# A change to a kernel

A Trainium2 kernel in raw Bass. Each change is traced through the code before it is run; then its result is given, and at the end why.

## The inputs

From the reference program:

~~~python
kernel_name = 'mk_xattn_ffn_d1_seqx_r2_3bbf11'
~~~

The reference program's inputs, by name, type and shape:

~~~text
x: float32 [8, 512, 512]
ctx_1024: float32 [8, 512, 512]
mask_BxS2_bf1: bool [8, 512]
L0_xattn_Wq: float32 [512, 512]
L0_xattn_bq: float32 [512]
L0_xattn_Wk: float32 [512, 512]
L0_xattn_bk: float32 [512]
L0_xattn_Wv: float32 [512, 512]
L0_xattn_bv: float32 [512]
L0_xattn_Wo: float32 [512, 512]
L0_xattn_bo: float32 [512]
L0_ffn_Ws: float32 [512, 8]
L0_ffn_bs: float32 [8]
L0_ffn_W1: float32 [8, 512, 2048]
L0_ffn_b1: float32 [8, 2048]
L0_ffn_W2: float32 [8, 2048, 512]
L0_ffn_b2: float32 [8, 512]
~~~

## The kernel

This version passes the check below. Parts that the changes do not touch are left out, as marked.

~~~python
from contextlib import ExitStack
import concourse.bass as bass
from concourse import mybir
F32 = mybir.dt.float32
F32R = mybir.dt.float32r
BF16 = mybir.dt.bfloat16
F16 = mybir.dt.float16
I32 = mybir.dt.int32
U8 = mybir.dt.uint8
ALU = mybir.AluOpType
ACT = mybir.ActivationFunctionType
AX = mybir.AxisListType
P = 128
QUAD = 32
BANK = 512
MASKED = 2.0 ** 100
class Sem:
    def __init__(self, ctx, nc, name):
        self.sem = ctx.enter_context(nc.semaphore(name))
        self.count = 0
class Queues:
    def __init__(self):
        self.steps = {"pe": [], "act": [], "dve": [], "pool": [], "sp": []}
    def put(self, engine, waits, run, done=None, by=1):
        if done is not None:
            done.count += by
        self.steps[engine].append((list(waits), run, done, by))
        return None if done is None else (done, done.count)
    def emit(self, engine, handle):
        reached = {}
        for waits, run, done, by in self.steps[engine]:
            for sem, value in waits:
                if reached.get(id(sem), 0) < value:
                    handle.wait_ge(sem.sem, value)
                    reached[id(sem)] = value
            last = run(handle)
            if done is not None:
                last.then_inc(done.sem, by)
def attention_moe_kernel(nc, x, ctx_in, mask, Wq, bq, Wk, bk, Wv, bv, Wo, bo,
                         Ws, bs, W1, b1, W2, b2, out, hn_rows, mask_rows):
    B, S, D = x.shape
    SK = ctx_in.shape[1]
    E = Ws.shape[1]
    F = W1.shape[2]
    DH = QUAD
    H = D // DH
    N = B * S
    K = N // E
    DC = D // P
    TB = S // P
    KT = SK // P
    NT = N // P
    HG = P // DH
    GB = H // HG
    NG = B * GB
    SCALE = float(DH) ** -0.5
    EPS = 1e-5
    ROW = hn_rows.shape[1]
# ... lines 59 to 63 left out
    put = q.put
    with ExitStack() as top:
        def sem(name):
            return Sem(top, nc, name)
        def sb(scope, name, shape, dt=F32):
            return scope.enter_context(nc.sbuf_tensor(name, shape, dt))
        NGEN = 6
        ps_att = top.enter_context(nc.psum_tensor("ps_att", [P, BANK], F32))
        ps_den = top.enter_context(nc.psum_tensor("ps_den", [P, BANK], F32))
        ps_gen = [top.enter_context(nc.psum_tensor(f"ps_gen{i}", [P, BANK], F32)) for i in range(NGEN)]
        ident = sb(top, "ident", [P, P])
        probs = sb(top, "probs", [P, NT, E])
        s_const = sem("s_const")
        s_bias_in = sem("s_bias_in")
        put("pool", [], lambda e: e.memset(ident[:, :], 0.0), s_const)
        t_zero = (s_const, s_const.count)
        t_ident = put("pool", [t_zero], lambda e: e.affine_select(
            out=ident[:, :], in_=ident[:, :], compare_op=ALU.not_equal, fill=1.0, base=0,
            pattern=[[-1, P]], channel_multiplier=1), s_const)
        gen_free = [[] for _ in range(NGEN)]
        gen_order = list(range(NGEN))
        deferred = []
        def flush():
            while deferred:
                deferred.pop(0)()
        gen_open = set()
        gen_late = set()
        def take_bank():
            i = next(k for k in gen_order if k not in gen_open)
            gen_order.remove(i)
            gen_order.append(i)
            if i in gen_late:
                flush()
            waits, gen_free[i] = gen_free[i], []
            return i, waits
        s_gen = sem("s_gen")
        s_ev_act = sem("s_ev_act")
        s_ev_dve = sem("s_ev_dve")
        def raw(ap):
            return ap.bitcast(F32)
        def three(psum, pairs, e):
            n = len(pairs)
            for i, ((wh, wl), (mh, ml)) in enumerate(pairs):
                e.matmul(psum, lhsT=wh, rhs=mh, start=(i == 0), stop=False)
                e.matmul(psum, lhsT=wh, rhs=ml, start=False, stop=False)
                last = e.matmul(psum, lhsT=wl, rhs=mh, start=False, stop=(i == n - 1))
            return last
        NX = 4
        s_hn_store = [sem(f"s_hn_store{i}") for i in range(NX)]
        s_probs_store = sem("s_probs_store")
        s_x1_store = [sem(f"s_x1_store{i}") for i in range(NX)]
        t_x1_all, t_hn_all = [], []
        with ExitStack() as p1:
            w_hi = {w: sb(p1, f"w{w}_hi", [P, DC, D], F32R) for w in "qkvo"}
            w_lo = {w: sb(p1, f"w{w}_lo", [P, DC, D], F32R) for w in "qkvo"}
            ws_sb = sb(p1, "ws_sb", [P, DC, QUAD])
            bs_b = sb(p1, "bs_b", [P, E])
            bo_b = sb(p1, "bo_b", [P, D])
            ones = sb(p1, "ones", [P, QUAD])
            bias_cols = sb(p1, "bias_cols", [P, 3 * DC])
            half = sb(p1, "half", [P, 1])
            keep_scale = sb(p1, "keep_scale", [P, B])
            xT = [sb(p1, f"xT_{k}", [P, DC, S], F32R) for k in ("hi", "lo")]
            cT = [sb(p1, f"cT_{k}", [P, DC, SK], F32R) for k in ("hi", "lo")]
            qk = {(w, k): sb(p1, f"{w}T_{k}", [P, S], F32R) for w in "qk" for k in ("hi", "lo")}
            NST = 3
            kst = [sb(p1, f"kst{i}", [P, HG, SK], F32R) for i in range(NST)]
            qst = [sb(p1, f"qst{i}", [P, HG, S], F32R) for i in range(NST)]
            ROW_MASK, ROWS_MAX, ROWS_ALL = 3 * DH, 3 * DH + 1, 3 * DH + 3
            v_sb = sb(p1, "v_sb", [P, KT, D])
            NP_ = 6
            p_ring = [sb(p1, f"p_ring{i}", [P, S]) for i in range(NP_)]
            x_in = [sb(p1, f"x_in{i}", [P, D]) for i in range(NX)]
            maxes = sb(p1, "maxes", [P, HG * TB])
            nmax = [sb(p1, f"nmax_{k}", [HG * TB, P], F32R) for k in ("hi", "lo")]
            rden = sb(p1, "rden", [P, S])
            att_n = sb(p1, "att_n", [P, S])
            oT = [sb(p1, f"oT_{k}", [P, GB, S], F32R) for k in ("hi", "lo")]
            hnT = sb(p1, "hnT", [P, DC, P])
            stat = [sb(p1, f"stat{i}", [P, 6]) for i in range(2)]
            mv = [sb(p1, f"mv{i}", [P, 2]) for i in range(2)]
            rstd = [sb(p1, f"rstd{i}", [P, 1]) for i in range(2)]
            rt_max = sb(p1, "rt_max", [P, TB])
            rt_sum = sb(p1, "rt_sum", [P, TB])
            ones_b = hnT[0:B, 0, :]
            mask_u8 = hnT[0:B, 1, :].bitcast(U8)
            bias_rows = hnT[0:3 * DC, 2, :]
            mask_neg = rden[0:B, :]
            x_in_free = [[] for _ in range(NX)]
            s_x_in = [sem(f"s_x_in{i}") for i in range(NX)]
            x_turn = [0]
            t_xT_read, t_cT_read = [], []
            s_ln = sem("s_ln")
            s_rs = sem("s_rs")
            s_norm = sem("s_norm")
            ln_turn = [0]
            ln_free = [[], []]
            def layernorm(src, dst, t_src, dst_free, then):
                i = ln_turn[0] % 2
                ln_turn[0] += 1
                t = put("dve", t_src + ln_free[i], lambda e: e.bn_stats(stat[i][:, :], src), s_ln)
                t_mv = put("dve", [t], lambda e: e.bn_aggr(mv[i][:, :], stat[i][:, :]), s_ln)
                t = put("dve", [t_mv], lambda e: e.tensor_scalar(rstd[i][:, :], mv[i][:, 1:2], EPS, None, ALU.add), s_ln)
                t = put("pool", [t, t_ws0], lambda e: e.tensor_tensor(rstd[i][:, :], rstd[i][:, :], half[:, :], ALU.pow), s_rs)
                def normalise():
                    tn = put("dve", [t] + dst_free(), lambda e: e.tensor_scalar(
                        dst, src, mv[i][:, 0:1], rstd[i][:, 0:1], ALU.subtract, ALU.mult), s_norm)
                    ln_free[i] = [tn]
                    then(tn)
                return normalise
            def store_split(bank, dst, view, bias, t_full, waits, stored, lo_waits=()):
                if bias is None:
                    t_hi = put("act", [t_full] + waits, lambda e: e.activation(dst[0], view, ACT.Copy), s_ev_act)
                else:
                    t_hi = put("act", [t_full, t_bias] + waits, lambda e: e.activation(
                        dst[0], view, ACT.Identity, bias=bias), s_ev_act)
                def lo():
                    w = [t_full, t_hi, *lo_waits] + waits
                    if bias is None:
                        t_lo = put("dve", w, lambda e: e.tensor_tensor(dst[1], view, raw(dst[0]), ALU.subtract), s_ev_dve)
                    else:
                        t_lo = put("dve", w, lambda e: e.scalar_tensor_tensor(
                            dst[1], view, bias, raw(dst[0]), ALU.add, ALU.subtract), s_ev_dve)
                    gen_free[bank] = [t_hi, t_lo]
                    gen_late.discard(bank)
                    stored(t_hi, t_lo)
                gen_late.add(bank)
                deferred.append(lo)
            t_tr = {}
            loaded = {}
            s_first_in = [sem(f"s_first_in{i}") for i in range(NX)]
            def load_tile(kind, b, t):
                engine, sems = ("sp", s_first_in) if b == 0 else ("pool", s_x_in)
                slot = x_turn[0] % NX
                x_turn[0] += 1
                src = (x_tok if kind == "x" else ctx_tok)[(b * TB + t) * P:(b * TB + t + 1) * P, :]
                tk = put(engine, x_in_free[slot], lambda e: e.dma_start(x_in[slot][:, :], src), sems[slot], 16)
                loaded[kind, b, t] = (slot, tk)
            def normalise_tile(b, t):
                slot, tk = loaded["x", b, t]
                deferred.append(layernorm(x_in[slot][:, :], x_in[slot][:, :], [tk], lambda: [],
                                          lambda tn: loaded.update({("x", b, t): (slot, tn)})))
            def transpose_tile(kind, b, t):
                slot, tk = loaded[kind, b, t]
                dst = xT if kind == "x" else cT
                bank, free = take_bank()
                def run(e):
                    for c in range(DC):
                        last = e.transpose(ps_gen[bank][:, c * P:(c + 1) * P], x_in[slot][:, c * P:(c + 1) * P], ident[:, :])
                    return last
                tf = put("pe", free + [tk, t_ident], run, s_gen)
                x_in_free[slot] = [tf]
                view = ps_gen[bank][:, :].rearrange("p (c t) -> p c t", c=DC)
                cols = [d[:, :, t * P:(t + 1) * P] for d in dst]
                old = t_xT_read if kind == "x" else t_cT_read
                store_split(bank, cols, view, None, tf, list(old),
                            lambda t_hi, t_lo: t_tr.setdefault((kind, b), []).extend([t_hi, t_lo]))
            put("pool", [], lambda e: e.memset(ones[:, :], 1.0), s_const)
            put("pool", [], lambda e: e.memset(half[:, :], -0.5), s_const)
            for i in range(NST):
                put("pool", [(s_const, s_const.count)], lambda e, i=i: e.memset(raw(kst[i][ROW_MASK:P, :, :]), 1.0), s_const)
                put("pool", [(s_const, s_const.count)], lambda e, i=i: e.memset(raw(qst[i][ROW_MASK:P, :, :]), 1.0), s_const)
            t_const = (s_const, s_const.count)
            s_w_in = [sem(f"s_w_in{i}") for i in range(NP_)]
            s_w_hi, s_w_lo = sem("s_w_hi"), sem("s_w_lo")
            stage_free = [[] for _ in range(NP_)]
            t_w, staged = {}, [0]
            def split_weight(w, c, stage, t_in):
                t_hi = put("act", [t_in], lambda e: e.activation(w_hi[w][:, c, :], stage[:, :], ACT.Copy), s_w_hi)
                t_lo = put("dve", [t_in, t_hi], lambda e: e.tensor_tensor(
                    w_lo[w][:, c, :], stage[:, :], raw(w_hi[w][:, c, :]), ALU.subtract), s_w_lo)
                t_w[w] = [t_hi, t_lo]
                return [t_hi, t_lo]
            def load_weight(w, src):
                def chunk(c):
                    slot = staged[0] % NP_
                    staged[0] += 1
                    t_in = put("sp", stage_free[slot], lambda e: e.dma_start(
                        p_ring[slot][:, :], src[c * P:(c + 1) * P, :]), s_w_in[slot], 16)
                    def split():
                        stage_free[slot] = split_weight(w, c, p_ring[slot], t_in)
                    return split
                return [chunk(c) for c in range(DC)]
            def load_wo(c):
                slot = x_turn[0] % NX
                x_turn[0] += 1
                t_in = put("pool", x_in_free[slot], lambda e: e.dma_start(
                    x_in[slot][:, :], Wo[c * P:(c + 1) * P, :]), s_x_in[slot], 16)
                wo_steps.append(lambda: x_in_free.__setitem__(slot, split_weight("o", c, x_in[slot], t_in)))
            wo_steps = []
            for t in range(TB):
                load_tile("c", 0, t)
            wk_steps = load_weight("k", Wk)
            for t in range(TB):
                transpose_tile("c", 0, t)
                flush()
                wk_steps[t]()
            put("sp", [], lambda e: e.dma_start(ws_sb[:, :, 0:E], Ws.rearrange("(c p) n -> p c n", p=P)), s_bias_in, 16)
            put("sp", [], lambda e: e.dma_start(bs_b[:, :], bs.rearrange("(a n) -> a n", a=1).to_broadcast([P, E])), s_bias_in, 16)
            put("sp", [], lambda e: e.dma_start(bo_b[:, :], bo.rearrange("(a n) -> a n", a=1).to_broadcast([P, D])), s_bias_in, 16)
            for n, v in enumerate((bq, bk, bv)):
                put("sp", [], lambda e, n=n, v=v: e.dma_start(
                    bias_rows[n * DC:(n + 1) * DC, :], v.rearrange("(c p) -> c p", p=P)), s_bias_in, 16)
            put("sp", [], lambda e: e.dma_start(mask_u8, mask), s_bias_in, 16)
            t_bias_in = (s_bias_in, s_bias_in.count)
            for t in range(TB):
                load_tile("x", 0, t)
            t_ws0 = put("pool", [t_const], lambda e: e.memset(ws_sb[:, :, E:QUAD], 0.0), s_const)
            s_mask = sem("s_mask")
            t = put("dve", [t_bias_in], lambda e: e.tensor_scalar(
                mask_neg, mask_u8, 1.0, MASKED, ALU.subtract, ALU.mult), s_mask)
            s_mask_store = sem("s_mask_store")
            t_mask = put("sp", [t], lambda e: e.dma_start(raw(mask_rows), mask_neg), s_mask_store, 16)
            mask_any = sb(p1, "mask_any", [B, 1])
            mask_diag = sb(p1, "mask_diag", [B, B])
            s_any = sem("s_any")
            t_ones_b = put("dve", [], lambda e: e.memset(ones_b, SCALE), s_any)
            t_any = put("dve", [t_bias_in], lambda e: e.reduce_max(mask_any[:, :], mask_u8, AX.X), s_any)
            t_any = put("dve", [t_any, t_ident], lambda e: e.tensor_scalar(
                mask_diag[:, :], ident[0:B, 0:B], mask_any[:, 0:1], None, ALU.mult), s_any)
            bank, free = take_bank()
            t = put("pe", free + [t_any, t_ones_b], lambda e, bank=bank: e.matmul(
                ps_gen[bank][:, 0:B], lhsT=ones_b, rhs=mask_diag[:, :], start=True, stop=True), s_gen)
            t_keep = put("dve", [t], lambda e, bank=bank: e.tensor_copy(keep_scale[:, :], ps_gen[bank][:, 0:B]), s_ev_dve)
            gen_free[bank] = [t_keep]
            bank, free = take_bank()
            t = put("pe", free + [t_bias_in, t_ident], lambda e, bank=bank: e.transpose(
                ps_gen[bank][:, 0:3 * DC], bias_rows, ident[0:3 * DC, 0:3 * DC]), s_gen)
            t_bias = put("dve", [t], lambda e, bank=bank: e.tensor_copy(bias_cols[:, :], ps_gen[bank][:, 0:3 * DC]), s_ev_dve)
            gen_free[bank] = [t_bias]
            wq_steps = load_weight("q", Wq)
            for t in range(TB):
                normalise_tile(0, t)
                flush()
                transpose_tile("x", 0, t)
                wq_steps[t]()
            flush()
            v_free = []
            t_v = {}
            def project_v(b, t):
                bank, free = take_bank()
                cols = slice(t * P, (t + 1) * P)
                tf = put("pe", free + t_tr["c", b] + t_w["v"], lambda e: three(
                    ps_gen[bank][:, :], [((cT[0][:, c, cols], cT[1][:, c, cols]),
                                          (w_hi["v"][:, c, :], w_lo["v"][:, c, :])) for c in range(DC)], e), s_gen)
                t_cT_read[:] = [tf]
                tv = put("act", [tf] + v_free, lambda e: e.activation(v_sb[:, t, :], ps_gen[bank][:, :], ACT.Copy), s_ev_act)
                gen_free[bank] = [tv]
                t_v[b] = tv
            s_stack = [{w: sem(f"s_stack_{w}{i}") for w in "qk"} for i in range(NST)]
            s_mask_row = [sem(f"s_mask_row{i}") for i in range(NST)]
            mask_of, t_mask_row = [None] * NST, [None] * NST
            stack_free = [[] for _ in range(NST)]
            t_stack = {}
            qk_free = {(w, k): [] for w in "qk" for k in ("hi", "lo")}
            s_stack_lo = [{w: sem(f"s_stack_lo_{w}{i}") for w in "qk"} for i in range(NST)]
            def project_qk(w, g):
                b, c4 = divmod(g, GB)
                k = g % NST
                src = xT if w == "q" else cT
                dst = qst[k] if w == "q" else kst[k]
                cols = slice(c4 * P, (c4 + 1) * P)
                held = {}
                def begin():
                    held["bank"], free = take_bank()
                    gen_open.add(held["bank"])
                    return free
                def finish(tf):
                    bank = held["bank"]
                    gen_open.discard(bank)
                    gen_order.remove(bank)
                    gen_order.append(bank)
                    (t_xT_read if w == "q" else t_cT_read)[:] = [tf]
                    n = ("q", "k").index(w) * DC + c4
                    store_split(bank, [qk[w, "hi"][:, :], qk[w, "lo"][:, :]], ps_gen[bank][:, :],
                                bias_cols[:, n:n + 1], tf, qk_free[w, "hi"], stack, qk_free[w, "lo"])
                def stack(*parts):
                    order = ("hi", "lo", "hi") if w == "q" else ("hi", "hi", "lo")
                    sems = {"hi": s_stack[k][w], "lo": s_stack_lo[k][w]}
                    for part in ("hi", "lo"):
                        for h in range(HG):
                            for r in range(3):
                                if order[r] != part:
                                    continue
                                put("pool" if w == "k" else "sp", [parts[("hi", "lo").index(part)], t_const] + stack_free[k],
                                    lambda e, h=h, r=r, part=part: e.dma_start(
                                        raw(dst[r * DH:(r + 1) * DH, h, :]), raw(qk[w, part][h * DH:(h + 1) * DH, :])), sems[part], 16)
                    t_hi_out, t_lo_out = [(sm, sm.count) for sm in sems.values()]
                    qk_free[w, "hi"], qk_free[w, "lo"] = [t_hi_out, parts[1]], [t_lo_out]
                    if w == "k" and mask_of[k] != b:
                        mask_of[k] = b
                        src_m = raw(mask_rows[b:b + 1, :]).rearrange("p (a n) -> p a n", a=1).to_broadcast([1, HG, SK])
                        t_mask_row[k] = put("sp", [t_mask, t_const] + stack_free[k], lambda e: e.dma_start(
                            raw(kst[k][ROW_MASK:ROW_MASK + 1, :, :]), src_m), s_mask_row[k], 16)
                    if w == "k":
                        t_stack["mask", g] = t_mask_row[k]
                    t_stack[w, g] = [t_hi_out, t_lo_out]
                def part(i):
                    free = begin() if i == 0 else []
                    wh, wl = w_hi[w][:, i, cols], w_lo[w][:, i, cols]
                    mh, ml = src[0][:, i, :], src[1][:, i, :]
                    psum = ps_gen[held["bank"]][:, :]
                    def run(e):
                        e.matmul(psum, lhsT=wh, rhs=mh, start=(i == 0), stop=False)
                        e.matmul(psum, lhsT=wh, rhs=ml, start=False, stop=False)
                        return e.matmul(psum, lhsT=wl, rhs=mh, start=False, stop=(i == DC - 1))
                    tiles = t_tr["x" if w == "q" else "c", b]
                    assert len(tiles) == 2 * TB
                    waits = free + tiles + t_w[w] if i == 0 else []
                    tf = put("pe", waits, run, s_gen)
                    if i == DC - 1:
                        finish(tf)
                return [lambda i=i: part(i) for i in range(DC)]
            s_max = sem("s_max")
            s_maxrow = [sem(f"s_maxrow{i}") for i in range(NST)]
            t_maxrow = {}
            maxes_free, nmax_free = [], []
            last_max = [None]
            def row_max(g, h, t):
                bank, free = take_bank()
                ks, qs = kst[g % NST], qst[g % NST]
                tf = put("pe", free + t_stack["q", g] + t_stack["k", g] + [t_stack["mask", g]], lambda e: e.matmul(
                    ps_gen[bank][:, :], lhsT=qs[0:ROWS_MAX, h, t * P:(t + 1) * P], rhs=ks[0:ROWS_MAX, h, :],
                    start=True, stop=True), s_gen)
                col = h * TB + t
                tm = put("dve", [tf] + maxes_free, lambda e: e.reduce_max(maxes[:, col:col + 1], ps_gen[bank][:, :], AX.X), s_max)
                gen_free[bank] = [tm]
                last_max[0] = (tf, tm)
            def max_rows(g):
                tf, tm = last_max[0]
                bank, free = take_bank()
                tt = put("pe", free + [tm, t_ident], lambda e: e.transpose(
                    ps_gen[bank][0:HG * TB, 0:P], maxes[:, :], ident[:, :]), s_gen)
                maxes_free[:] = [tt]
                view = ps_gen[bank][0:HG * TB, 0:P]
                t_hi = put("act", [tt] + nmax_free, lambda e: e.activation(nmax[0][:, :], view, ACT.Copy, scale=-1.0), s_ev_act)
                def lo():
                    t_lo = put("dve", [tt, t_hi] + nmax_free, lambda e: e.scalar_tensor_tensor(
                        nmax[1][:, :], view, -1.0, raw(nmax[0][:, :]), ALU.mult, ALU.subtract), s_ev_dve)
                    gen_free[bank] = [t_hi, t_lo]
                    gen_late.discard(bank)
                    sm = s_maxrow[g % NST]
                    for r in range(2):
                        row = ROWS_MAX + r
                        dst = qst[g % NST][row:row + 1, :, :].rearrange("p h (t n) -> p (h t) n", n=P)
                        put("pool", [t_hi, t_lo, tf], lambda e, r=r, dst=dst: e.dma_start(raw(dst), raw(nmax[r][:, :])), sm, 16)
                    nmax_free[:] = [(sm, sm.count)]
                    t_maxrow[g] = (sm, sm.count)
                gen_late.add(bank)
                deferred.append(lo)
            s_st, s_exp, s_av = sem("s_st"), sem("s_exp"), sem("s_av")
            p_free = [[] for _ in range(NP_)]
            p_slot = {}
            sc_turn = [0]
            def scores(g, kt, h):
                ks, qs = kst[g % NST], qst[g % NST]
                slot = sc_turn[0] % NP_
                bank, free = take_bank()
# ... lines 422 to 425 left out
                if kt == KT - 1:
                    stack_free[g % NST] = [ts]
                b = g // GB
                te = put("act", [ts, t_keep] + p_free[slot], lambda e: e.activation(
# ... lines 430 to 437 left out
            soon = []
            nrm_free = [t_mask, t_bias, t_keep]
            def attend(g, kt, psum):
                b, c4 = divmod(g, GB)
                slots = [p_slot[g, kt, h] for h in range(HG)]
                def run(e):
                    for h in range(HG):
                        w = v_sb[:, kt, (c4 * HG + h) * DH:(c4 * HG + h + 1) * DH] if psum is ps_att else ones[:, :]
                        last = e.matmul(psum[h * DH:(h + 1) * DH, :], lhsT=w, rhs=p_ring[slots[h][0]][:, :],
                                        start=(kt == 0), stop=(kt == KT - 1))
                    return last
                ta = put("pe", [s[1] for s in slots] + [t_v[b], t_const] + (list(att_free) if kt == 0 else []), run, s_av)
                for s in slots:
                    p_free[s[0]] = [ta]
# ... lines 452 to 461 left out
                def quarter(n):
                    c = slice(n * P, (n + 1) * P)
                    t = put("dve", [tc], lambda e: e.reciprocal(rden[:, c], rden[:, c]), s_rd)
                    tr[:] = [t]
                def divide():
                    tr[:] = [put("dve", [ta] + tr, lambda e: e.tensor_tensor(att_n[:, :], att_n[:, :], rden[:, :], ALU.mult), s_rd)]
                def split_output():
                    tn = tr[0]
                    bias = bias_cols[:, 2 * DC + c4:2 * DC + c4 + 1]
                    free = list(oT_free)
                    th = put("act", [tn, t_bias] + free, lambda e: e.activation(
                        oT[0][:, c4, :], att_n[:, :], ACT.Identity, bias=bias), s_oh)
                    def lo():
                        tl = put("dve", [tn, th] + free, lambda e: e.scalar_tensor_tensor(
                            oT[1][:, c4, :], att_n[:, :], bias, raw(oT[0][:, c4, :]), ALU.add, ALU.subtract), s_ol)
                        nrm_free[:] = [th, tl]
                        t_oT[b, c4] = [th, tl]
                    deferred.append(lo)
# ... lines 480 to 483 left out
            def normalise_x1(b, t):
                x1_normal.pop(b * TB + t)()
            def load_residual(b, t):
                rows = slice((b * TB + t) * P, (b * TB + t + 1) * P)
                xs = x_turn[0] % NX
                x_turn[0] += 1
                tr = put("pool", x_in_free[xs], lambda e: e.dma_start(x_in[xs][:, :], x_tok[rows, :]), s_x_in[xs], 16)
                residual[b, t] = (xs, tr)
            def add_bias(b, t):
                xs, tr = residual[b, t]
                tr = put("pool", [tr, t_bias_in], lambda e: e.tensor_tensor(x_in[xs][:, :], x_in[xs][:, :], bo_b[:, :], ALU.add), s_x1)
                residual[b, t] = (xs, tr)
# ... lines 496 to 502 left out
                def run(e):
                    for c in chunks:
                        oh, ol = oT[0][:, c, cols], oT[1][:, c, cols]
                        wh, wl = w_hi["o"][:, c, :], w_lo["o"][:, c, :]
                        e.matmul(ps_gen[bank][:, :], lhsT=oh, rhs=wh, start=(c == 0), stop=False)
                        e.matmul(ps_gen[bank][:, :], lhsT=oh, rhs=wl, start=False, stop=False)
                        last = e.matmul(ps_gen[bank][:, :], lhsT=ol, rhs=wh, start=False, stop=(c == GB - 1))
                    return last
                return put("pe", free + t_oT[b, chunks[-1]] + t_w["o"], run, s_gen)
            def output_tile(b, t, chunks=tuple(range(GB))):
# ... lines 513 to 522 left out
                gen_free[bank] = [t1]
                ts = put("sp", [t1], lambda e: e.dma_start(out_tok[rows, :], x1[:, :]), s_x1_store[xs], 16)
                def store_row(th):
                    tsh = put("sp", [th], lambda e: e.dma_start(hn_rows[rows, 0:D], x1[:, :]), s_hn_store[xs], 16)
                    t_hn[n] = (xs, th, tsh)
                x1_normal[n] = layernorm(x1[:, :], x1[:, :], [t1], lambda: [ts], store_row)
# ... lines 529 to 531 left out
            def hnT_of(n):
                return hnT if n < NT - TB else v_sb[:, n - (NT - TB), :].rearrange("p (c t) -> p c t", c=DC)
            def route_tile(b, t):
                n = b * TB + t
                slot, th, tsh = t_hn[n]
                bank, free = take_bank()
                def run(e):
                    for c in range(DC):
                        last = e.transpose(ps_gen[bank][:, c * P:(c + 1) * P], x_in[slot][:, c * P:(c + 1) * P], ident[:, :])
                    return last
                tf = put("pe", free + [th], run, s_gen)
                x_in_free[slot] = [tf, tsh]
                own = hnT_of(n)
                tc = put("act", [tf] + (hnT_free if own is hnT else v_free), lambda e: e.activation(
                    own[:, :, :], ps_gen[bank][:, :].rearrange("p (c t) -> p c t", c=DC), ACT.Copy), s_ev_act)
                gen_free[bank] = [tc]
                held_hnT[n] = tc
            def logits_tile(b, t):
# ... lines 550 to 552 left out
                def run(e):
                    for c in range(DC):
                        last = e.matmul(ps_gen[bank][c * QUAD:(c + 1) * QUAD, 0:P], lhsT=ws_sb[:, c, :], rhs=own[:, c, :],
                                        start=True, stop=True)
                    return last
                tf = put("pe", free + [held_hnT[n], t_bias_in, t_ws0], run, s_gen)
                lgT = own[:, 0, :]
                held_lg[n] = put("act", [tf], lambda e: e.activation(
                    lgT, ps_gen[bank][:, 0:P], ACT.Copy), s_ev_act)
                gen_free[bank] = [held_lg[n]]
            def logits_back(b, t):
                n = b * TB + t
                bank, free = take_bank()
                tf = put("pe", free + [held_lg[n]], lambda e: e.transpose(ps_gen[bank][:, 0:P], hnT_of(n)[:, 0, :], ident[:, :]), s_gen)
                hnT_free[:] = [tf]
                parts = ps_gen[bank][:, 0:P].rearrange("p (c w) -> p w c", w=QUAD)[:, 0:E, :]
                ts = put("dve", [tf], lambda e: e.reduce_sum(probs[:, n, :], parts, AX.X), s_ev_dve)
                gen_free[bank] = [ts]
                tl = put("dve", [ts], lambda e: e.tensor_tensor(probs[:, n, :], probs[:, n, :], bs_b[:, :], ALU.add), s_lg)
                if t == TB - 1:
                    softmax_rows(b, tl)
            def softmax_rows(b, t):
                v = probs[:, b * TB:(b + 1) * TB, :]
                def wide(a):
                    return a[:, :].rearrange("p (t a) -> p t a", a=1).to_broadcast([P, TB, E])
# ... lines 578 to 582 left out
                t = put("dve", [t], lambda e: e.tensor_tensor(v, v, wide(rt_sum), ALU.mult), s_lg)
                rows = hn_rows[b * S:(b + 1) * S, D:D + E].rearrange("(t p) e -> p t e", p=P)
                put("sp", [t], lambda e: e.dma_start(rows, v), s_probs_store, 16)
                return t
            GAPS = 5 * KT
            places = []
            def place(a, b, steps):
                for k, step in enumerate(steps):
                    places.append((a + (b - a) * (k + 0.5) / len(steps), step))
            def each(f, *args):
                return [lambda t=t: f(*args, t) for t in range(TB)]
            for i in range(2, NG):
                k_at, q_at = {2: ((0.0, 0.13), (0.3, 0.45)), 0: ((0.0, 0.14), (0.26, 0.42))}.get(i % GB, ((0.03, 0.22), (0.23, 0.42)))
                place(i - 2 + k_at[0], i - 2 + k_at[1], project_qk("k", i))
                place(i - 2 + q_at[0], i - 2 + q_at[1], project_qk("q", i))
            for i in range(1, NG):
                place(i - 1 + (0.0 if i % GB == 0 else -0.1), i - 1 + 0.66, [lambda h=h, t=t, i=i: row_max(i, h, t) for h in range(HG) for t in range(TB)])
                place(i - 1 + 0.71, i - 1 + 0.74, [lambda i=i: max_rows(i)])
            for b in range(B):
                i = b * GB
                place(i + 0.13, i + 0.28, each(project_v, b))
                if b > 0:
                    place(i - 3 - 0.1, i - 3 + 0.22, each(load_tile, "c", b))
                    place(i - 3 + 0.5, i - 3 + 0.9, each(transpose_tile, "c", b))
                    place(i - 3 + 0.6, i - 3 + 0.95, each(load_tile, "x", b))
                    place(i - 3 + 0.75, i - 2 + 0.12, each(normalise_tile, b))
                    place(i - 2, i - 2 + 0.24, each(transpose_tile, "x", b))
            for b in range(B - 1):
                at = (b + 1) * GB + 0.5
                for step, shift in ((load_residual, -0.24), (add_bias, -0.12), (output_tile, 0.0), (normalise_x1, 0.14), (route_tile, 0.2),
                                    (logits_tile, 0.25), (logits_back, 0.3)):
                    place(at + shift, at + shift + 0.52, each(step, b))
            place(0.0, 0.3, [lambda c=c: load_wo(c) for c in range(DC)])
            place(0.4, 0.85, [lambda c=c: wo_steps[c]() for c in range(DC)])
            places.sort(key=lambda p: p[0])
            for step in project_qk("k", 0) + project_qk("q", 0) + project_qk("k", 1) + project_qk("q", 1) :
                step()
                flush()
            wv_steps = load_weight("v", Wv)
            for h in range(HG):
                for t in range(TB):
                    row_max(0, h, t)
                wv_steps[h]()
            max_rows(0)
            flush()
            def fill(time):
                flush()
                if soon:
                    soon.pop(0)()
                while places and places[0][0] < time:
                    places.pop(0)[1]()
            for i in range(NG):
                for kt in range(KT):
                    before = (i, kt - 1) if kt else (i - 1, KT - 1)
                    time = [i + (5 * kt + n) / GAPS for n in range(1, 6)]
                    scores(i, kt, 0)
# ... lines 639 to 649 left out
                    fill(time[4])
                flush()
            flush()
            for t in range(TB):
                load_residual(B - 1, t)
# ... lines 655 to 660 left out
            while soon:
                soon.pop(0)()
            flush()
            for t in range(TB):
                output_tile(B - 1, t, (GB - 1,))
# ... lines 666 to 669 left out
            for f in (logits_tile, logits_back):
                for t in range(TB):
                    f(B - 1, t)
            t_probs = (s_lg, s_lg.count)
            t_x1_all = [(s, s.count) for s in s_x1_store]
            t_hn_all = [(s, s.count) for s in (*s_hn_store, s_probs_store)]
            t_part1 = [(s, s.count) for s in (s_gen, s_st, s_av, s_ev_act, s_ev_dve, s_exp, s_oh, s_ol, s_nrm, s_rd,
                                              s_norm, s_hnT, s_lg, s_x1)] + t_x1_all + t_hn_all
        FB = 2 * P
        NPIECE = F // FB
        NF = F // P
        TT = K // P
        with ExitStack() as p3:
            NR, NS = 3, 3
            idx = sb(p3, "idx", [P, E, TT], I32)
            w1_raw = [sb(p3, f"w1_raw{i}", [P, DC, FB]) for i in range(NR)]
            w2_raw = [sb(p3, f"w2_raw{i}", [P, 2, D]) for i in range(NR)]
            w1s = [[sb(p3, f"w1_{k}{i}", [P, DC, FB], F32R) for k in ("hi", "lo")] for i in range(NS)]
            w2s = [[sb(p3, f"w2_{k}{i}", [P, 2, D], F32R) for k in ("hi", "lo")] for i in range(NS)]
            rows = [sb(p3, f"rows{i}", [P, ROW]) for i in range(2 * TT)]
            b1_raw = sb(p3, "b1_raw", [P, P])
            b1_cols = sb(p3, "b1_cols", [P, P])
# ... lines 692 to 698 left out
            def load_piece(n):
                ex, j = pieces[n]
                r = n % NR
                w1v = W1[ex, :, j * FB:(j + 1) * FB].rearrange("(c p) f -> p c f", p=P)
                w2v = W2[ex, j * FB:(j + 1) * FB, :].rearrange("(c p) d -> p c d", p=P)
                ta = put("sp", raw_free[r], lambda e: e.dma_start(w1_raw[r][:, :, :], w1v), s_w1_in[r], 16)
                tb = put("sp", raw_free[r], lambda e: e.dma_start(w2_raw[r][:, :, :], w2v), s_w2_in[r], 16)
                t_in[n] = (ta, tb)
            def split_early(n):
                got = []
                for k, (rw, sp_) in enumerate(((w1_raw[n], w1s[n]), (w2_raw[n], w2s[n]))):
                    th = put("act", [t_in[n][k]] + t_part1, lambda e, rw=rw, sp_=sp_: e.activation(
                        sp_[0][:, :, :], rw[:, :, :], ACT.Copy), s_split_act)
                    tl = put("pool", [th], lambda e, rw=rw, sp_=sp_: e.tensor_tensor(
                        sp_[1][:, :, :], rw[:, :, :], raw(sp_[0][:, :, :]), ALU.subtract), s_split_pool)
                    got.append(tl)
                raw_free[n] = [tl]
                t_sp[n] = got
            def split_piece(n):
                r, s = n % NR, n % NS
                got = []
                for k, (rw, sp_) in enumerate(((w1_raw[r], w1s[s]), (w2_raw[r], w2s[s]))):
                    th = put("dve", [t_in[n][k]] + split_free[s][k], lambda e, rw=rw, sp_=sp_: e.tensor_copy(
                        sp_[0][:, :, :], rw[:, :, :]), s_split)
                    tl = put("dve", [th], lambda e, rw=rw, sp_=sp_: e.tensor_tensor(
                        sp_[1][:, :, :], rw[:, :, :], raw(sp_[0][:, :, :]), ALU.subtract), s_split)
                    got.append(tl)
                raw_free[r] = [tl]
                t_sp[n] = got
# ... lines 728 to 730 left out
            HALF = E // 2
            A_N, B_N = QUAD, K // QUAD
            TOK0 = N // 2
            STEP_BITS = 2
            SHIFTS = range(30 - STEP_BITS, -1, -STEP_BITS)
            NCAND = 1 << STEP_BITS
# ... lines 737 to 740 left out
            same = sb(p2, "same", [P, P])
# ... lines 742 to 765 left out
            def dve(waits, run):
                return put("dve", waits, run, s_sel)
            def pool(waits, run):
                return put("pool", waits, run, s_c2)
            t = pool(t_part1, lambda e: e.iota(tok[:, :].rearrange("p (t e) -> p t e", e=E), pattern=[[P, NT], [0, E]], base=-TOK0,
                                               channel_multiplier=1, allow_small_or_imprecise_dtypes=True))
# ... lines 772 to 788 left out
            def run(e):
                for r in range(2):
                    last = e.transpose(ps_gen[bank][:, r * P:(r + 1) * P],
                                       probs[:, r * 16:(r + 1) * 16, :].rearrange("p t e -> p (t e)"), ident[:, :])
                return last
# ... lines 794 to 811 left out
            def run(e):
                for n in range(NT):
                    last = e.matmul(ps_den[:, 0:E], lhsT=ones_h[:, :], rhs=marks[:, n, 0, :], start=(n == 0), stop=(n == NT - 1))
                return last
            t_above = put("pe", [t_marks, t_c2], run, s_tot2)
            def run(e):
                e.matmul(ps_att[:, :], lhsT=tri[:, :], rhs=marks[:, :, :, :].rearrange("p t m e -> p (t m e)"), start=True, stop=False)
                for n in range(NT - 1):
                    last = e.matmul(ps_att[:, (n + 1) * 2 * E:], lhsT=ones_h[:, :],
                                    rhs=marks[:, n:n + 1, :, :].rearrange("p t m e -> p t (m e)").to_broadcast([P, NT - 1 - n, 2 * E]),
                                    start=False, stop=(n == NT - 2))
                return last
# ... lines 824 to 843 left out
                def run(e, hf=hf, psum=psum):
                    for n in range(NT):
                        c = slice(n * E + hf * HALF, n * E + (hf + 1) * HALF)
                        last = e.matmul(psum[:, 0:HALF * B_N], lhsT=hot_a[:, c, :].rearrange("p e a -> p (e a)"),
                                        rhs=hot_b[:, :, c].rearrange("p b e -> p e b"), start=(n == 0), stop=(n == NT - 1))
                    return last
# ... lines 850 to 858 left out
            hT = [[sb(p3, f"hT_{k}{i}", [P, DC, K], F32R) for k in ("hi", "lo")] for i in range(2)]
            gel = [sb(p3, f"gel{i}", [P, K]) for i in range(2)]
            gel_s = [[sb(p3, f"gel_{k}{i}", [P, K], F32R) for k in ("hi", "lo")] for i in range(2)]
# ... lines 862 to 879 left out
            def gather(ex):
                for tt in range(TT):
                    slot = (ex % 2) * TT + tt
                    t_rows[ex, tt] = put("pool", rows_free[slot] + [t_idx[ex]] + t_hn_all, lambda e, slot=slot, tt=tt: e.indirect_dma_start(
                        rows[slot][:, :], None, hn_rows[:, :], bass.IndirectOffsetOnAxis(ap=idx[:, ex, tt:tt + 1], axis=0)), s_rows[slot], 16)
# ... lines 885 to 890 left out
                def run(e):
                    for c in range(DC):
                        last = e.transpose(psum[:, c * P:(c + 1) * P], rows[slot][:, c * P:(c + 1) * P], ident[:, :])
                    return last
# ... lines 895 to 928 left out
                def run(e, tiles=range(TT)):
                    for tt in tiles:
                        c = slice(tt * P, (tt + 1) * P)
                        gh, gl = gel_s[k][0][:, c], gel_s[k][1][:, c]
                        wh, wl = w[0][:, j % 2, :], w[1][:, j % 2, :]
                        e.matmul(ps_y[tt], lhsT=gh, rhs=wh, start=(j == 0), stop=False)
                        e.matmul(ps_y[tt], lhsT=gh, rhs=wl, start=False, stop=False)
                        last = e.matmul(ps_y[tt], lhsT=gl, rhs=wh, start=False, stop=(j == NF - 1))
                    return last
# ... lines 938 to 949 left out
            def load_b2(ex):
                k = ex % 2
                t_b2[ex] = put("sp", b2_free[k] + t_part2 + t_part1, lambda e: e.dma_start(
                    b2_b[k][:, :], b2[ex:ex + 1, :].to_broadcast([P, D])), s_b2[k], 16)
# ... lines 954 to 1002 left out
            def _(e):
                q.emit("sp", e)
            @block.gpsimd
            def _(e):
                q.emit("pool", e)
            @block.scalar
            def _(e):
                q.emit("act", e)
            @block.vector
            def _(e):
                q.emit("dve", e)
            @block.tensor
            def _(e):
                q.emit("pe", e)
_INS = ['x', 'ctx_1024', 'mask_BxS2_bf1', 'L0_xattn_Wq', 'L0_xattn_bq', 'L0_xattn_Wk', 'L0_xattn_bk', 'L0_xattn_Wv',
        'L0_xattn_bv', 'L0_xattn_Wo', 'L0_xattn_bo', 'L0_ffn_Ws', 'L0_ffn_bs', 'L0_ffn_W1', 'L0_ffn_b1', 'L0_ffn_W2',
        'L0_ffn_b2']
def kernel(**inputs):
# ... lines 1021 to 1025 left out
    for name in _INS:
        a = np.ascontiguousarray(inputs[name])
        arrays[f"in_{name}"] = a
        args.append(nc.dram_tensor(f"in_{name}", a.shape, mybir.dt.from_np(a.dtype), kind="ExternalInput").ap())
    b, s, d = inputs['x'].shape
    e = inputs['L0_ffn_Ws'].shape[1]
    out = nc.dram_tensor("out_x", (b, s, d), F32, kind="ExternalOutput").ap()
    hn_rows = nc.dram_tensor("hn_rows", (b * s, d + e), F32, kind="Internal").ap()
    mask_rows = nc.dram_tensor("mask_rows", inputs['mask_BxS2_bf1'].shape, F32R, kind="Internal").ap()
# ... lines 1035 to 1038 left out
~~~

## The check

Each version is built for the chip and then run in the instruction-level simulator with its race detector on. The run must end, and the outputs must be finite and agree with the reference within bounds. A version can fail by a data race, a semaphore race, a deadlock, NaN or inf, wrong values, a read of memory that it has not written, or a refusal by the build. The simulator fills memory that was never written with NaN and refuses most reads of bytes that still belong to an earlier tile.

## Change 1, to the kernel above

~~~diff
--- before.py
+++ after.py
@@ -164,7 +164,7 @@
                 t = put("dve", t_src + ln_free[i], lambda e: e.bn_stats(stat[i][:, :], src), s_ln)
                 t_mv = put("dve", [t], lambda e: e.bn_aggr(mv[i][:, :], stat[i][:, :]), s_ln)
                 t = put("dve", [t_mv], lambda e: e.tensor_scalar(rstd[i][:, :], mv[i][:, 1:2], EPS, None, ALU.add), s_ln)
-                t = put("pool", [t, t_ws0], lambda e: e.tensor_tensor(rstd[i][:, :], rstd[i][:, :], half[:, :], ALU.pow), s_rs)
+                t = put("pool", [t, (s_const, s_const.count)], lambda e: e.tensor_tensor(rstd[i][:, :], rstd[i][:, :], half[:, :], ALU.pow), s_rs)
                 def normalise():
                     tn = put("dve", [t] + dst_free(), lambda e: e.tensor_scalar(
                         dst, src, mv[i][:, 0:1], rstd[i][:, 0:1], ALU.subtract, ALU.mult), s_norm)
@@ -191,13 +191,18 @@
                 deferred.append(lo)
             t_tr = {}
             loaded = {}
-            s_first_in = [sem(f"s_first_in{i}") for i in range(NX)]
+            s_first_in = {kind: [sem(f"s_first_{kind}{i}") for i in range(TB)] for kind in "xc"}
+            def tile_in(kind, b, slot):
+                return v_sb[:, slot, :] if (kind, b) == ("c", 0) else x_in[slot][:, :]
             def load_tile(kind, b, t):
-                engine, sems = ("sp", s_first_in) if b == 0 else ("pool", s_x_in)
-                slot = x_turn[0] % NX
-                x_turn[0] += 1
                 src = (x_tok if kind == "x" else ctx_tok)[(b * TB + t) * P:(b * TB + t + 1) * P, :]
-                tk = put(engine, x_in_free[slot], lambda e: e.dma_start(x_in[slot][:, :], src), sems[slot], 16)
+                if b == 0:
+                    slot = t
+                    tk = put("sp", [], lambda e: e.dma_start(tile_in(kind, b, slot), src), s_first_in[kind][t], 16)
+                else:
+                    slot = x_turn[0] % NX
+                    x_turn[0] += 1
+                    tk = put("pool", x_in_free[slot], lambda e: e.dma_start(x_in[slot][:, :], src), s_x_in[slot], 16)
                 loaded[kind, b, t] = (slot, tk)
             def normalise_tile(b, t):
                 slot, tk = loaded["x", b, t]
@@ -207,12 +212,14 @@
                 slot, tk = loaded[kind, b, t]
                 dst = xT if kind == "x" else cT
                 bank, free = take_bank()
+                tile = tile_in(kind, b, slot)
                 def run(e):
                     for c in range(DC):
-                        last = e.transpose(ps_gen[bank][:, c * P:(c + 1) * P], x_in[slot][:, c * P:(c + 1) * P], ident[:, :])
+                        last = e.transpose(ps_gen[bank][:, c * P:(c + 1) * P], tile[:, c * P:(c + 1) * P], ident[:, :])
                     return last
                 tf = put("pe", free + [tk, t_ident], run, s_gen)
-                x_in_free[slot] = [tf]
+                if (kind, b) != ("c", 0):
+                    x_in_free[slot] = [tf]
                 view = ps_gen[bank][:, :].rearrange("p (c t) -> p c t", c=DC)
                 cols = [d[:, :, t * P:(t + 1) * P] for d in dst]
                 old = t_xT_read if kind == "x" else t_cT_read
@@ -220,9 +227,6 @@
                             lambda t_hi, t_lo: t_tr.setdefault((kind, b), []).extend([t_hi, t_lo]))
             put("pool", [], lambda e: e.memset(ones[:, :], 1.0), s_const)
             put("pool", [], lambda e: e.memset(half[:, :], -0.5), s_const)
-            for i in range(NST):
-                put("pool", [(s_const, s_const.count)], lambda e, i=i: e.memset(raw(kst[i][ROW_MASK:P, :, :]), 1.0), s_const)
-                put("pool", [(s_const, s_const.count)], lambda e, i=i: e.memset(raw(qst[i][ROW_MASK:P, :, :]), 1.0), s_const)
             t_const = (s_const, s_const.count)
             s_w_in = [sem(f"s_w_in{i}") for i in range(NP_)]
             s_w_hi, s_w_lo = sem("s_w_hi"), sem("s_w_lo")
@@ -251,13 +255,20 @@
                     x_in[slot][:, :], Wo[c * P:(c + 1) * P, :]), s_x_in[slot], 16)
                 wo_steps.append(lambda: x_in_free.__setitem__(slot, split_weight("o", c, x_in[slot], t_in)))
             wo_steps = []
+            for kind in "xc":
+                for t in range(TB):
+                    load_tile(kind, 0, t)
             for t in range(TB):
-                load_tile("c", 0, t)
-            wk_steps = load_weight("k", Wk)
-            for t in range(TB):
+                normalise_tile(0, t)
                 transpose_tile("c", 0, t)
                 flush()
-                wk_steps[t]()
+                transpose_tile("x", 0, t)
+            flush()
+            t_ones_rows = {}
+            def ones_rows(i):
+                for rows in (kst[i], qst[i]):
+                    t_ones_rows[i] = put("pool", [(s_const, s_const.count), (s_rs, s_rs.count)], lambda e, rows=rows: e.memset(raw(rows[ROW_MASK:P, :, :]), 1.0), s_const)
+            ones_rows(0)
             put("sp", [], lambda e: e.dma_start(ws_sb[:, :, 0:E], Ws.rearrange("(c p) n -> p c n", p=P)), s_bias_in, 16)
             put("sp", [], lambda e: e.dma_start(bs_b[:, :], bs.rearrange("(a n) -> a n", a=1).to_broadcast([P, E])), s_bias_in, 16)
             put("sp", [], lambda e: e.dma_start(bo_b[:, :], bo.rearrange("(a n) -> a n", a=1).to_broadcast([P, D])), s_bias_in, 16)
@@ -266,9 +277,8 @@
                     bias_rows[n * DC:(n + 1) * DC, :], v.rearrange("(c p) -> c p", p=P)), s_bias_in, 16)
             put("sp", [], lambda e: e.dma_start(mask_u8, mask), s_bias_in, 16)
             t_bias_in = (s_bias_in, s_bias_in.count)
-            for t in range(TB):
-                load_tile("x", 0, t)
-            t_ws0 = put("pool", [t_const], lambda e: e.memset(ws_sb[:, :, E:QUAD], 0.0), s_const)
+            wk_steps = load_weight("k", Wk)
+            t_ws0 = put("pool", [(s_const, s_const.count)], lambda e: e.memset(ws_sb[:, :, E:QUAD], 0.0), s_const)
             s_mask = sem("s_mask")
             t = put("dve", [t_bias_in], lambda e: e.tensor_scalar(
                 mask_neg, mask_u8, 1.0, MASKED, ALU.subtract, ALU.mult), s_mask)
@@ -291,13 +301,10 @@
                 ps_gen[bank][:, 0:3 * DC], bias_rows, ident[0:3 * DC, 0:3 * DC]), s_gen)
             t_bias = put("dve", [t], lambda e, bank=bank: e.tensor_copy(bias_cols[:, :], ps_gen[bank][:, 0:3 * DC]), s_ev_dve)
             gen_free[bank] = [t_bias]
-            wq_steps = load_weight("q", Wq)
-            for t in range(TB):
-                normalise_tile(0, t)
-                flush()
-                transpose_tile("x", 0, t)
-                wq_steps[t]()
-            flush()
+            for step in wk_steps:
+                step()
+            for step in load_weight("q", Wq):
+                step()
             v_free = []
             t_v = {}
             def project_v(b, t):
@@ -345,7 +352,7 @@
                             for r in range(3):
                                 if order[r] != part:
                                     continue
-                                put("pool" if w == "k" else "sp", [parts[("hi", "lo").index(part)], t_const] + stack_free[k],
+                                put("pool" if w == "k" else "sp", [parts[("hi", "lo").index(part)], t_ones_rows[k]] + stack_free[k],
                                     lambda e, h=h, r=r, part=part: e.dma_start(
                                         raw(dst[r * DH:(r + 1) * DH, h, :]), raw(qk[w, part][h * DH:(h + 1) * DH, :])), sems[part], 16)
                     t_hi_out, t_lo_out = [(sm, sm.count) for sm in sems.values()]
@@ -353,7 +360,7 @@
                     if w == "k" and mask_of[k] != b:
                         mask_of[k] = b
                         src_m = raw(mask_rows[b:b + 1, :]).rearrange("p (a n) -> p a n", a=1).to_broadcast([1, HG, SK])
-                        t_mask_row[k] = put("sp", [t_mask, t_const] + stack_free[k], lambda e: e.dma_start(
+                        t_mask_row[k] = put("sp", [t_mask, t_ones_rows[k]] + stack_free[k], lambda e: e.dma_start(
                             raw(kst[k][ROW_MASK:ROW_MASK + 1, :, :]), src_m), s_mask_row[k], 16)
                     if w == "k":
                         t_stack["mask", g] = t_mask_row[k]
@@ -615,7 +622,7 @@
             place(0.0, 0.3, [lambda c=c: load_wo(c) for c in range(DC)])
             place(0.4, 0.85, [lambda c=c: wo_steps[c]() for c in range(DC)])
             places.sort(key=lambda p: p[0])
-            for step in project_qk("k", 0) + project_qk("q", 0) + project_qk("k", 1) + project_qk("q", 1) :
+            for step in project_qk("k", 0) + project_qk("q", 0) + [lambda: ones_rows(1), lambda: ones_rows(2)] + project_qk("k", 1) + project_qk("q", 1) :
                 step()
                 flush()
             wv_steps = load_weight("v", Wv)
~~~

### Trace

1. The diff, hunk by hunk.
 - `layernorm`: the Pool `ALU.pow` step waits on `(s_const, s_const.count)` instead of `t_ws0`. It touches `rstd`, `half`, `s_rs`.
 - `s_first_in` becomes a dict of TB semaphores per kind. `tile_in` sends context tiles of batch 0 to `v_sb[:, slot, :]`, all others to `x_in[slot]`. `load_tile` for b == 0 uses slot = t, no waits, and leaves `x_turn` alone.
 - `transpose_tile` reads `tile`, and sets `x_in_free` only when the tile lies in `x_in`.
 - The six memsets of rows 96..127 of `kst`/`qst` go, so `t_const` is an earlier count.
 - The eight tile loads come first; the x and c work of batch 0 is interleaved; `ones_rows(i)` and `t_ones_rows` are new; `ones_rows(0)` is called.
 - `load_weight("k")` moves behind the bias loads; `t_ws0` waits on the current `s_const` count.
 - The Wk and Wq splits run after `t_bias`.
 - `stack` and the mask row wait on `t_ones_rows[k]`.
 - `ones_rows(1)` and `ones_rows(2)` go between the projections of groups 0 and 1.

2. Sizes. `ps_gen[bank][:, :]` of 512 columns receives `rhs=src[0][:, i, :]` of S columns and `view` holds DC*128 columns. So S = SK = 512, D = 512, TB = KT = DC = 4. The router transposes `probs[:, r*16:(r+1)*16]` for r = 0, 1, so NT = 32 and B = 8. Slot t runs 0..3, inside NX = 4 and inside `v_sb`'s KT = 4; `v_sb[:, slot, :]` is [128, 512], the shape of a tile.

3. Is `half` written before the first pow? The Pool queue puts `ident` zero (1), affine_select (2), `ones` (3), `half` (4). `normalise_tile(0, 0)` is called later, when the count is 4, so the pow waits `s_const >= 4`. Only Pool puts raise `s_const`, and every increment counted stands earlier in the same queue, so later calls with counts such as 11 cannot block on something behind them. Nothing reads `t_ws0` before its assignment any more; the remaining printed user is `logits_tile`, which runs later.

4. Do the new early loads race on `x_in`? x tiles 0..3 go to slots 0..3, c tiles to `v_sb`, so all eight destinations are distinct and unwritten. Each has its own semaphore reaching 16 once. The next users of `x_in` are the four `load_wo` calls: `x_turn` is 0, giving slots 0..3, and they wait `x_in_free[slot] = [tf]`, the x transpose's `s_gen` value. Formerly `x_turn` stood at 8, also slot 0. The load is ordered before that transpose through normalise (`tk` into bn_stats, then `s_ln`, `s_rs`, `s_norm`).

5. Can `project_v` overwrite a c tile in `v_sb` that PE still reads? `v_free` is empty. `tv` waits `tf`, whose `s_gen` value comes after all eight batch-0 transposes. The Trainium skill (TensorE) states that MATMULs start and complete in program order, and a transpose is a MATMUL; in addition `tf` waits `t_tr["c", 0]`, whose ACT entries each waited for their transpose. The DMA write is ordered through `tk` to the transpose. `attend` waits `t_v[b]` before reading values. These bytes are clean.

6. The interleaved loop by hand.
 - t = 0: DVE gets bn_stats, bn_aggr, add; Pool gets pow; normalise is deferred. c0 takes bank 0, its low part is deferred. `flush()` emits normalise x0, then lo c0. `loaded["x",0,0]` now holds `tn`, so x0 on bank 1 waits `tn`.
 - t = 1: statistics in set 1; c1 on bank 2; flush emits lo x0, normalise x1, lo c1; x1 on bank 3.
 - t = 2: set 0 again, `ln_free[0] = [tn]` from t = 0, already emitted. Banks 4 and 5.
 - t = 3: c3 on bank 0 and x3 on bank 1, whose `gen_free` entries were set by earlier flushes.
 The final flush gives eight entries in both `t_tr` lists, as the assertion demands.

7. Does this interleaving form a cycle? lo x0 on DVE waits ACT hi x0, which waits PE x0, which waits normalise x0, earlier on DVE. Normalise waits pow on Pool; Pool has only pows and constants ahead of it, and `ones_rows(0)` comes behind. ACT and PE take c0, x0, c1, x1 in the same order. No cycle appears.

8. `s_const` afterwards: `ones_rows(0)` waits 4 and `s_rs` 4, raises to 5 (`kst[0]`), then waits 5 and raises to 6 (`qst[0]`). `t_ones_rows[0]` ends at 6 and covers both buffers despite being overwritten. `t_ws0` is 7. `ones_rows(1)` yields 8, 9; `ones_rows(2)` yields 10, 11. Each memset waits for its predecessor, so no value can be met by a different increment. Start partition 96 and 32 partitions are the memsets' former shape.

9. Is `t_ones_rows[k]` defined when `stack` reads it? `stack` runs inside deferred `lo`, after the fourth part of a projection and its `flush()`. Group 0: key 0 exists. Evaluating `project_qk("k", 1)` early only builds closures; its parts run after both lambdas, so keys 1 and 2 exist. Group 2 and later are in `places`, still later. The lambdas carry literal arguments, so late binding is harmless.

10. Who still relies on the shorter `t_const` (4)? `attend` needs `ones`, count 3. The rows matter as follows: `row_max` reads `qst` row 96, ordered by `t_stack["q", g]`, whose SP DMAs waited 6, 9 or 11. The mask DMA onto `kst` row 96 waits the same value. `max_rows` writes `qst` rows 97, 98 after `tf`, which waited for the stacks. `kst` rows 97, 98 keep their ones, visible through the k stack. Part of `scores` is left out, but PE has by then passed those stack waits in `row_max` for the same group.

11. Weight staging: Wk uses `p_ring` 0..3, Wq 4, 5, 0, 1, Wv 2..5. Are the waits registered in time? All `wk_steps` run before `load_weight("q", Wq)` builds its DMAs, so slots 0 and 1 wait the Wk splits; Wq is split before Wv is loaded. SP holds the mask store, waiting only for DVE and the bias loads, ahead of Wq; DVE reaches it without needing Wq. The list is complete before its first `step()`, as needed.

12. Bias scratch: `bias_rows`, `mask_u8`, `ones_b` live in `hnT` and `mask_neg` in `rden`; none of the moved x or c work touches either. The two small bank users take banks 2 and 3 with `gen_free` set by the flush. Four added semaphores leave the named total below the 256 on the core, of which some are reserved, and no SBUF tensor is added.

13. Weighing: no fault was found. The riskiest new access is ACT's write of `v_sb` over the staged context tiles; `put("act", [tf] + v_free, ...)` with `tf` behind all transposes closes it. Second is the late ones fill, closed by `t_ones_rows[k]` in the stack and mask waits. The forecast is that the version passes.

Verdict before the run: it passes the check (chance of passing: 90 in 100).

### Result

The version passed the check.

## Why change 1 passed

A near version failed with a data race:

~~~text
RaceCondition: Single-core race (core 0)
WRITE(p_ring0) without proper synchronization with prior op WRITE(p_ring0) that updates s_w_in0 to 16, but this WRITE only waited on s_w_in0 >= 0. Both are SDMA packets (numbered per (queue, engine) ring, over the whole run, in the order their producers registered them): prior is packets on HWDGE queue of SP (qSPDynamicHW) engines 0,1,2,3,4,5,6,7,8,9,10,11,12,13,14,15 (#15 on engine 0); current is packets on HWDGE queue of SP (qSPDynamicHW) engines 0,1,2,3,4,5,6,7,8,9,10,11,12,13,14,15 (#21 on engine 0): same ring (engine 0), but no packet from #15 up to (not including) #21 carries DMB or WB,  [cut]
[cut]
~~~

From that version to this one:

~~~diff
--- before.py
+++ after.py
@@ -165,5 +165,5 @@
                 t_mv = put("dve", [t], lambda e: e.bn_aggr(mv[i][:, :], stat[i][:, :]), s_ln)
                 t = put("dve", [t_mv], lambda e: e.tensor_scalar(rstd[i][:, :], mv[i][:, 1:2], EPS, None, ALU.add), s_ln)
-                t = put("pool", [t, t_const], lambda e: e.tensor_tensor(rstd[i][:, :], rstd[i][:, :], half[:, :], ALU.pow), s_rs)
+                t = put("pool", [t, (s_const, s_const.count)], lambda e: e.tensor_tensor(rstd[i][:, :], rstd[i][:, :], half[:, :], ALU.pow), s_rs)
                 def normalise():
                     tn = put("dve", [t] + dst_free(), lambda e: e.tensor_scalar(
@@ -268,5 +268,5 @@
             def ones_rows(i):
                 for rows in (kst[i], qst[i]):
-                    t_ones_rows[i] = put("pool", [t_const], lambda e, rows=rows: e.memset(raw(rows[ROW_MASK:P, :, :]), 1.0), s_const)
+                    t_ones_rows[i] = put("pool", [(s_const, s_const.count), (s_rs, s_rs.count)], lambda e, rows=rows: e.memset(raw(rows[ROW_MASK:P, :, :]), 1.0), s_const)
             ones_rows(0)
             put("sp", [], lambda e: e.dma_start(ws_sb[:, :, 0:E], Ws.rearrange("(c p) n -> p c n", p=P)), s_bias_in, 16)
@@ -278,6 +278,6 @@
             put("sp", [], lambda e: e.dma_start(mask_u8, mask), s_bias_in, 16)
             t_bias_in = (s_bias_in, s_bias_in.count)
-            wk_steps, wq_steps = load_weight("k", Wk), load_weight("q", Wq)
-            t_ws0 = put("pool", [t_const], lambda e: e.memset(ws_sb[:, :, E:QUAD], 0.0), s_const)
+            wk_steps = load_weight("k", Wk)
+            t_ws0 = put("pool", [(s_const, s_const.count)], lambda e: e.memset(ws_sb[:, :, E:QUAD], 0.0), s_const)
             s_mask = sem("s_mask")
             t = put("dve", [t_bias_in], lambda e: e.tensor_scalar(
@@ -302,5 +302,7 @@
             t_bias = put("dve", [t], lambda e, bank=bank: e.tensor_copy(bias_cols[:, :], ps_gen[bank][:, 0:3 * DC]), s_ev_dve)
             gen_free[bank] = [t_bias]
-            for step in wk_steps + wq_steps:
+            for step in wk_steps:
+                step()
+            for step in load_weight("q", Wq):
                 step()
             v_free = []
~~~

The easiest break is the reuse of the staging ring. `slot = staged[0] % NP_` with six slots gives Wk slots 0 to 3 and Wq slots 4, 5, 0, 1. Each DMA takes `stage_free[slot]` at the moment `put` is called, and that list is filled only when `split()` runs.

In the near version `wk_steps, wq_steps = load_weight("k", Wk), load_weight("q", Wq)` built both sets before any split. Wq chunk 2 was therefore put on slot 0 with an empty list. The message names that pair: WRITE(p_ring0) after WRITE(p_ring0) that raises `s_w_in0` to 16, while the second "only waited on s_w_in0 >= 0". Both are SP DMAs.

Here `for step in wk_steps:` runs first, so `load_weight("q", Wq)` finds `[t_hi, t_lo]` of Wk chunk 0 in `stage_free[0]`. ACT's split waited for the load's 16, and DVE's waited for both, so the write follows the load and its readers. Slot 1 is covered the same way.

The deciding rule, that waits are fixed when `put` is called, comes from the code. The Trainium skill's DMA page adds that only the completion semaphore orders two DMAs, not a shared queue. The kernel before the change was protected too: `wk_steps[t]()` ran before `load_weight("q", Wq)`.

The trace in hindsight. The forecast was right. Step 11 decided it: slots 0 to 3, then 4, 5, 0, 1, then 2 to 5, with all Wk splits run before the Wq DMAs are built. The recount agrees, as do the `s_const` values 4, 6, 7, 9 and 11, the eight tile loads, the four added semaphores and banks 2 and 3. Step 10 touches `scores`, which is partly left out, but rests on the printed stack waits of `row_max`. The pass settles, for the simulator, the doubts over `v_sb` staging, the interleaved order and the late ones fill. The chip was not run.

To carry over. When loads through a staging ring are moved relative to the steps that free its slots, number the slots and check that each free list is already filled when the reusing DMA's waits are captured.
